# A change to a kernel

A Trainium2 kernel in raw Bass. Each change is traced through the code before it is run; then its result is given, and at the end why.

## The inputs

The reference program's inputs, by name, type and shape:

~~~text
L0_attn_x: float32 [2, 2048, 256]
L0_attn_Wqkv_w: float32 [768, 256]
L0_attn_Wqkv_b: float32 [768]
L0_attn_proj: float32 [24, 16]
L0_attn_out_w: float32 [256, 256]
L0_attn_out_b: float32 [256]
L0_ffn_cn_w1: float32 [256, 256]
L0_ffn_cn_b1: float32 [256]
L0_ffn_cn_w2: float32 [256, 128]
L0_ffn_cn_b2: float32 [128]
L0_ffn_cn_w3: float32 [128, 64]
L0_ffn_cn_b3: float32 [64]
L0_ffn_cn_w4: float32 [64, 1]
L0_ffn_cn_b4: float32 [1]
L0_ffn_gc_w1: float32 [256, 128]
L0_ffn_gc_b1: float32 [128]
L0_ffn_gc_w2: float32 [128, 64]
L0_ffn_gc_b2: float32 [64]
L0_ffn_gc_w3: float32 [64, 1]
L0_ffn_gc_b3: float32 [1]
L0_ffn_adaptive_range: float32 [1]
~~~

## The kernel

This version passes the check below. Parts that the changes do not touch are left out, as marked.

~~~python
from contextlib import ExitStack
from math import sqrt
import concourse.bass as bass
from concourse import mybir
ds = bass.ds
ALU = mybir.AluOpType
ACT = mybir.ActivationFunctionType
F32 = mybir.dt.float32
F16 = mybir.dt.float16
BF16 = mybir.dt.bfloat16
AX_X = mybir.AxisListType.X
P = 128
# ... lines 13 to 15 left out
def macaron_kernel(nc, x_in, wqkv, bqkv, proj, wout, bout, cn_w1, cn_b1, cn_w2, cn_b2, cn_w3, cn_b3,
                   cn_w4, cn_b4, gc_w1, gc_b1, gc_w2, gc_b2, gc_w3, gc_b3, adaptive_range, out):
    BATCH, SEQ, DM = x_in.shape
    NBLK = BATCH * SEQ // P
    BLK_B = SEQ // P
    HALVES = DM // P
# ... lines 22 to 30 left out
    with ExitStack() as keep:
        def sb(name, shape, dt, scope=keep):
            return scope.enter_context(nc.sbuf_tensor(name, shape, dt))
        def psum(name, shape, scope, dt=F32):
# ... lines 35 to 190 left out
        def ffn(name, first, last, weights=None):
# ... lines 192 to 620 left out
        HEADS, DH = 16, DM // 16
        FEAT = proj.shape[0]
        STRIP = 32
        PER_G = P // STRIP
        GROUPS = HEADS // PER_G
        HALF_HEADS = HEADS // 2
# ... lines 627 to 633 left out
        def first_ffn_and_attention():
            with ExitStack() as scope:
                wq_s = [sb(f"wq_s_{part}", [P, HALVES, HEADS * STRIP], F16, scope) for part in ("high", "low")]
                wk_s = [sb(f"wk_s_{part}", [P, HALVES, HEADS * STRIP], F16, scope) for part in ("high", "low")]
                w_vq = [sb(f"w_vq_{part}", [P, HALVES, 2 * DM], F16, scope) for part in ("high", "low")]
                w_qf = [sb(f"w_qf_{part}", [P, HALVES, HEADS * FEAT], F16, scope) for part in ("high", "low")]
# ... lines 640 to 648 left out
                penalty = sb("penalty", [P, NBLK + 1], F32, scope)
                has_prev = sb("has_prev", [P, NBLK + 1], F32, scope)
# ... lines 651 to 654 left out
                stair_own_l = sb("stair_own_l", [P, P], BF16, scope)
                stair_prev_l = sb("stair_prev_l", [P, P], BF16, scope)
                stair_own_r = sb("stair_own_r", [P, HEADS, P], BF16, scope)
                stair_prev_r = sb("stair_prev_r", [P, HEADS, P], BF16, scope)
                gmask = sb("gmask", [P, 2, P], BF16, scope)
                diag_strips = sb("diag_strips", [P, PER_G, STRIP], F32, scope)
                def attention_weights(scope):
# ... lines 662 to 665 left out
                    BANKS = 4
# ... lines 667 to 810 left out
                def key_features(outer):
                    TILES = NBLK // BLK_T
                    with ExitStack() as scope:
# ... lines 814 to 842 left out
                        with nc.Block() as block:
# ... lines 844 to 946 left out
                            def _(dve):
# ... lines 948 to 958 left out
                                def keys(n):
# ... lines 960 to 962 left out
                                    for q in range(2):
                                        own = slice(q * P // 2, (q + 1) * P // 2)
# ... lines 965 to 980 left out
                                steps = [0]
# ... lines 982 to 1003 left out
                                for b in range(BATCH):
                                    nc.vector.tensor_copy(
                                        kmax_tok[:, b * BLK_B:(b + 1) * BLK_B, :],
                                        ps_spread[:, b * HEADS:(b + 1) * HEADS].unsqueeze(1).broadcast_to([P, BLK_B, HEADS]))
# ... lines 1008 to 1022 stand in the diff
                        qf_tok = sb("qf_tok", [P, HEADS, FEAT], F32, scope)
                        qf_pad = sb("qf_pad", [P, HEADS, STRIP], F32, scope)
# ... lines 1025 to 1031 left out
                        kf_high = sb("kf_high", [P, RING, GROUPS, P], F16, scope)
# ... lines 1033 to 1049 stand in the diff
                        r_local = sb("r_local", [P, HEADS], F32, scope)
# ... lines 1051 to 1059 left out
                        ps_local = psum("ps_local", [P, GROUPS * P], scope)
                        ps_global = psum("ps_global", [P, GROUPS * P], scope)
                        def pair(item):
                            return pairs[item % 3]
                        PASSES = ((0, x_high), (1, x_high), (0, x_low))
                        def S(name):
                            return sem("a_" + name, scope)
                        cleared, cleared_dve = S("cleared"), S("cleared_dve")
# ... lines 1068 to 1074 stand in the diff
                        qf_exp_ready, qf_pad_ready = S("qf_exp_ready"), S("qf_pad_ready")
# ... lines 1076 to 1082 stand in the diff
                        max_turned, max_rows_ready, max_placed = S("max_turned"), S("max_rows_ready"), S("max_placed")
                        f_product, f_ready = S("f_product"), S("f_ready")
                        ks_product, p_ready = S("ks_product"), S("p_ready")
                        global_done, local_done = S("global_done"), S("local_done")
# ... lines 1087 to 1092 left out
                        def wait(eng, signal, count):
                            if not isinstance(count, int) or count > 0:
                                eng.wait_ge(signal, count)
                        def flat(v):
                            return v.rearrange("p a b -> p (a b)")
# ... lines 1098 to 1103 left out
                        with nc.Block() as block:
                            @block.gpsimd
                            def _(pool):
                                def low_x(f, par):
                                    pool.wait_ge(x_high_ready, f + 1)
                                    nc.gpsimd.tensor_tensor(x_low[:, par % 2, :, :], xn_ch[:, :, ds(f * P, P)],
                                                            x_high[:, par % 2, :, :], ALU.subtract).then_inc(x_ready, 1)
                                nc.gpsimd.memset(scaled_eps[:, :], FEATURE_EPS * FSCALE).then_inc(cleared, 1)
# ... lines 1112 to 1114 left out
                                last.then_inc(cleared, 1)
                                pool.wait_ge(cleared, 2)
                                nc.gpsimd.memset(v_ext[:, :, :, DH:DH + 1], 1.0).then_inc(cleared, 1)
                                def front(f, par):
                                    pool.wait_ge(kf32_ready, f + 1)
                                    pool.wait_ge(kf_high_ready, f + 1)
# ... lines 1121 to 1128 stand in the diff
                                                            ALU.subtract).then_inc(k_mix_ready, 1)
                                    pool.wait_ge(qf_max_ready, f + 1)
                                    nc.gpsimd.tensor_tensor(qf_tok[:, :, :], qf_tok[:, :, :],
# ... lines 1132 to 1141 stand in the diff
                                    x_row = x_tok[:, ds(n, 1), :].rearrange("p a c -> p (a c)")
                                    nc.gpsimd.tensor_tensor(x_row, x_row, b_o[:, :], ALU.add).then_inc(x_biased, 1)
# ... lines 1144 to 1149 left out
                            def _(sp):
                                def one_block(n, par):
                                    sp.wait_ge(max_rows_ready, n + 1)
                                    sp.dma_start(stair_own_r[0:1, :, :], max_rows[0:HEADS, :]).then_inc(max_placed, 16)
# ... lines 1154 to 1156 left out
                            def _(pe):
                                def queries_keys(f, par):
                                    pe.wait_ge(x_ready, f + 1)
                                    wait(pe, qs_max, GROUPS * (f - 1) + 1)
                                    dst = pair(3)
# ... lines 1162 to 1171 left out
                                def values(f, par):
                                    wait(pe, f_ready, 2 * GROUPS * (f - 1) + 2)
                                    dst = pair(8)
# ... lines 1175 to 1182 left out
                                def turn_features(f):
# ... lines 1184 to 1187 left out
                                    dst = pair(13)
# ... lines 1189 to 1191 left out
                                    for g in range(GROUPS):
                                        m = nc.tensor.transpose(dst[:, 1, g * P:(g + 1) * P], kf32[:, g, :], ident[:, :])
                                    m.then_inc(turned, 1)
# ... lines 1195 to 1201 stand in the diff
                                        wait(pe, p_ready, GROUPS * (n - 1) + 2)
                                    if g == 1:
                                        if isinstance(n, int) and n == 0:
                                            pe.wait_ge(kf_tok_ready, 1)
                                        wait(pe, p_ready, GROUPS * (n - 1) + 3)
                                    if g == 2:
                                        wait(pe, p_ready, GROUPS * n)
                                    if g == 3:
# ... lines 1210 to 1224 stand in the diff
                                    pe.wait_ge(penal_ready, n + 1)
                                    dst = pair(10)
                                    nc.tensor.transpose(dst[:, 1, :].bitcast(BF16)[0:2 * HEADS, 0:P],
                                                        neg_max[:, :, :].rearrange("p a h -> p (a h)"), ident16[:, :])\
                                        .then_inc(max_turned, 1)
                                    if isinstance(n, int) and n == 0:
                                        pe.wait_ge(cleared, 3)
                                    before = (par - 1) % RING
                                    for g in range(GROUPS):
                                        m = nc.tensor.matmul(dst[:, 0, g * P:(g + 1) * P],
                                                             kf_tok[:, before % 2, g * P:(g + 1) * P],
                                                             flat(v_ext[:, before, g * PER_G:(g + 1) * PER_G, :]),
                                                             start=True, stop=True)
                                    m.then_inc(inc_product, 1)
# ... lines 1239 to 1245 stand in the diff
                                        pe.wait_ge(qs_max, GROUPS * (n + 1))
# ... lines 1247 to 1249 left out
                                            pe.wait_ge(k32_ready, 2)
# ... lines 1251 to 1263 stand in the diff
                                    wait(pe, state_ready, n)
                                    if isinstance(n, int) and n == 0:
                                        pe.wait_ge(cleared, 3)
                                    for g in range(GROUPS):
                                        m = nc.tensor.matmul(ps_global[:, g * P:(g + 1) * P], state[:, g, :],
# ... lines 1269 to 1294 stand in the diff
                                    if g == 1:
                                        pe.wait_ge(f_ready, 2 * GROUPS * (n + 1))
                                    if g == 2:
                                        pe.wait_ge(kf_tok_ready, n + 2)
# ... lines 1299 to 1313 stand in the diff
                                    pe.wait_ge(k32_ready, n + 3)
                                    dst = pair(6)
# ... lines 1316 to 1320 left out
                                def turn_context(n, last=False):
# ... lines 1322 to 1324 left out
                                    dst = pair(11)
# ... lines 1326 to 1329 left out
                                def output_product(n):
                                    pe.wait_ge(ctx_ch_ready, n + 1)
                                    dst = pair(11)
# ... lines 1333 to 1339 left out
                                def one_block(n, par):
                                    tail = not (isinstance(n, int) and n == 0)
                                    nxt = (par + 1) % RING
# ... lines 1343 to 1349 left out
                                    if tail:
# ... lines 1351 to 1376 stand in the diff
                                dst = pair(6)
# ... lines 1378 to 1385 left out
                            def _(act):
# ... lines 1387 to 1395 left out
                                def key_exponentials(f):
# ... lines 1397 to 1402 left out
                                    if isinstance(f, int) and f == 0:
                                        act.wait_ge(cleared, 1)
                                    wait(act, kf_low_ready, f)
                                    wait(act, turned, f)
                                    nc.scalar.activation(kf32[:, :, :], log_blk[:, :, :], ACT.Identity,
# ... lines 1408 to 1416 stand in the diff
                                        .then_inc(k_lowhigh_ready, 1)
                                    act.wait_ge(kf32_ready, f + 1)
                                    wait(act, f_product, 2 * GROUPS * (f - 2))
                                    nc.scalar.activation(kf_high[:, par, :, :], kf32[:, :, :], ACT.Copy)\
                                        .then_inc(kf_high_ready, 1)
                                def query_squares(f):
                                    act.wait_ge(q_tok_ready, f + 1)
# ... lines 1424 to 1427 left out
                                def turned_features(f, par):
                                    act.wait_ge(turned, f + 1)
                                    wait(act, state_read, f - 1)
                                    dst = pair(13)
                                    nc.scalar.activation(flat(qf32[:, par % 2, :, :]), dst[:, 0, :], ACT.Copy)\
# ... lines 1433 to 1441 stand in the diff
                                    wait(act, y_product, n)
                                    nc.scalar.activation(flat(ctx_ch[:, :, :]), pair(11)[:, 0, 0:DM], ACT.Copy)\
# ... lines 1444 to 1447 left out
                                act.wait_ge(cleared, 3)
# ... lines 1449 to 1454 left out
                                def one_block(n, par):
                                    tail = not (isinstance(n, int) and n == 0)
                                    nxt = (par + 1) % RING
# ... lines 1458 to 1467 left out
                                    nc.scalar.activation(max_rows[:, :], pair(10)[:, 1, :].bitcast(BF16)[0:2 * HEADS, 0:P],
                                                         ACT.Copy).then_inc(max_rows_ready, 1)
                                    if tail:
                                        context_turned(n - 1)
                                    feature_exponentials(n + 1)
# ... lines 1473 to 1486 stand in the diff
                                act.wait_ge(log_loaded, 16 * (NBLK + 2))
                            @block.vector
                            def _(dve):
                                def queries_keys(f):
                                    src = pair(3)
                                    dve.wait_ge(qk_product, f + 1)
                                    wait(dve, q_low_ready, f)
                                    wait(dve, k_mix_ready, f)
                                    for which, bias, dst, ready in ((0, bq_s, q32, q32_ready), (1, bk_s, k32, k32_ready)):
                                        nc.vector.scalar_tensor_tensor(
                                            dst[:, :, :], src[:, which, :].rearrange("p (g q) -> p g q", q=P), 1.0 / WSCALE,
                                            bias[:, :].unsqueeze(2).broadcast_to([P, GROUPS, P]), ALU.mult, ALU.add)\
                                            .then_inc(ready, 1)
# ... lines 1500 to 1506 stand in the diff
                                                                   ALU.mult, ALU.add)\
# ... lines 1508 to 1517 left out
                                def feature_maxima(f, par):
# ... lines 1519 to 1521 left out
                                    nc.vector.tensor_reduce(q_norm[:, :], q_tok[:, :].rearrange("p (h d) -> p h d", d=DH), AX_X,
                                                            ALU.add).then_inc(q_norm_ready, 1)
                                    dve.wait_ge(q_norm_ready, f + 1)
                                    dve.wait_ge(qf_max_ready, f + 1)
                                    nc.vector.scalar_tensor_tensor(q_scale[:, :], q_norm[:, :], -SCALE / 2, qf_max[:, :],
                                                                   ALU.mult, ALU.add).then_inc(q_scale_ready, 1)
                                    dve.wait_ge(q_scale_ready, f + 1)
# ... lines 1529 to 1547 stand in the diff
                                    nc.vector.tensor_scalar(qf_pad[:, :, 0:FEAT], qf_tok[:, :, :], FEATURE_EPS, FSCALE,
                                                            ALU.add, ALU.mult).then_inc(qf_pad_ready, 1)
                                def maximum(n, par, g):
                                    dve.wait_ge(qs_product, GROUPS * n + g + 1)
# ... lines 1552 to 1567 stand in the diff
                                    nc.vector.tensor_scalar(neg_max[:, 0, :], row_top[:, :], -1.0, None, ALU.mult)\
                                        .then_inc(neg_max_ready, 1)
                                    dve.wait_ge(neg_max_ready, n + 1)
                                    nc.vector.tensor_scalar(neg_max[:, 1, :], neg_max[:, 0, :], penalty[:, ds(n, 1)], None,
                                                            ALU.add).then_inc(penal_ready, 1)
                                def lift_argument(n, par):
# ... lines 1574 to 1576 left out
                                    nc.vector.scalar_tensor_tensor(lift_arg[:, :], neg_max[:, 0, :], -1.0,
                                                                   g_scale[:, par % 2, :], ALU.mult, ALU.subtract)\
                                        .then_inc(lift_arg_ready, 1)
                                def masked_features(n, par, g):
# ... lines 1581 to 1594 stand in the diff
# ... lines 1595 to 1605 left out
                                def normalise(n, par):
                                    src = pair(6)
# ... lines 1608 to 1642 left out
                                def statistics(n):
# ... lines 1644 to 1650 stand in the diff
                                dve.wait_ge(cleared_dve, 1)
                                dve.wait_ge(cleared, 3)
# ... lines 1653 to 1662 stand in the diff
# ... lines 1663 to 1678 left out
# ... lines 1679 to 1686 stand in the diff
                                normalise(NBLK - 1, (NBLK - 1) % RING)
# ... lines 1688 to 1691 left out
                with ExitStack() as prep:
# ... lines 1693 to 1695 left out
                    with ExitStack() as early:
                        weights = attention_weights(early)
# ... lines 1698 to 1723 left out
~~~

## The check

Each version is built for the chip and then run in the instruction-level simulator with its race detector on. The run must end, and the outputs must be finite and agree with the reference within bounds. A version can fail by a data race, a semaphore race, a deadlock, NaN or inf, wrong values, a read of memory that it has not written, or a refusal by the build. The simulator fills memory that was never written with NaN and refuses most reads of bytes that still belong to an earlier tile. The race detector takes semaphore waits and drains, with what follows from them, as order. Queue order serves between TensorE's matmuls and transposes, except in the row-tile case below; on another engine it does not order a compute instruction's write after an earlier compute instruction's read, whatever the distance. It also counts as data races, when nothing orders them, two engines on one PSUM bank and 32-partition quadrant, reads included; two matmuls from different row tiles of one tiling mode into one bank and quadrant; and two Pool instructions in which different Q7 cores both read or both write the same 16 partitions, the cores being counted from each operand's start partition. A wait on an engine's compute instruction covers its earlier compute instructions. Most reads of SBUF or PSUM bytes last written under another tensor's name are refused, padding included.

## Change 1, to the kernel above

~~~diff
--- before.py
+++ after.py
@@ -1008,15 +1008,20 @@
                 def attention_blocks(outer):
                     RING = 4
                     FEATURE_ITEMS = (5, 7, 9, 12)
+                    ITEMS, ROWS, GS = 4, 2, 2
+                    def heads_of(item):
+                        half, rows = divmod(item, 2)
+                        return [(bank, gi, GS * half + gi, ROWS * rows + bank) for gi in range(GS) for bank in range(ROWS)]
+                    def strip(r):
+                        return slice(r * STRIP, (r + 1) * STRIP)
                     with ExitStack() as scope:
                         x_high = sb("x_high", [P, 2, HALVES, P], F16, scope)
                         x_low = sb("x_low", [P, 2, HALVES, P], F16, scope)
                         q32 = sb("q32", [P, GROUPS, P], F32, scope)
                         k32 = sb("k32", [P, GROUPS, P], F32, scope)
-                        q_high = sb("q_high", [P, GROUPS, P], F16, scope)
-                        q_low = sb("q_low", [P, GROUPS, P], F16, scope)
+                        q_parts = [sb(f"q_{part}", [P, 2, GROUPS, P], F16, scope) for part in ("high", "low")]
+                        q_high, q_low = q_parts
                         k_lowhigh = sb("k_lowhigh", [P, GROUPS, P], F16, scope)
-                        q_bd = sb("q_bd", [P, 2, 2, GROUPS, PER_G, P], F16, scope)
                         k_mix = sb("k_mix", [P, GROUPS, RING, P], F16, scope)
                         v_ext = sb("v_ext", [P, RING, HEADS, STRIP], F32, scope)
                         q_tok = sb("q_tok", [P, DM], F32, scope)
@@ -1033,17 +1038,16 @@
                         kf_low = sb("kf_low", [P, RING, GROUPS, P], F16, scope)
                         kf_tok = sb("kf_tok", [P, 2, HEADS * STRIP], F32, scope)
                         qf32 = sb("qf32", [P, 2, GROUPS, P], F32, scope)
-                        qf_high = sb("qf_high", [P, GROUPS, P], F16, scope)
-                        qf_low = sb("qf_low", [P, GROUPS, P], F16, scope)
-                        qf_bd = sb("qf_bd", [P, 2, 1, GROUPS, PER_G, P], F16, scope)
-                        block_max = sb("block_max", [P, GROUPS, PER_G, 2], F32, scope)
+                        qf_parts = [sb(f"qf_{part}", [P, 2, GROUPS, P], F16, scope) for part in ("high", "low")]
+                        qf_high, qf_low = qf_parts
+                        block_max = sb("block_max", [P, GS, PER_G, GS, 2], F32, scope)
                         row_top = sb("row_top", [P, HEADS], F32, scope)
                         neg_max = sb("neg_max", [P, 2, HEADS], BF16, scope)
                         max_rows = sb("max_rows", [2 * HEADS, P], BF16, scope)
                         lift_arg = sb("lift_arg", [P, HEADS], F32, scope)
                         lift_exp = sb("lift_exp", [P, 2, HEADS], F32, scope)
-                        probs = sb("probs", [P, 2, 2, PER_G, P], F32, scope)
-                        feats = sb("feats", [P, 2, 2, PER_G, P], F32, scope)
+                        probs = sb("probs", [P, ITEMS, ROWS, GS, 2, P], F32, scope)
+                        feats = sb("feats", [P, ITEMS, ROWS, GS, 2, P], F32, scope)
                         state = sb("kv_state", [P, GROUPS, P], F32, scope)
                         state_inc = sb("kv_state_inc", [P, GROUPS, P], F32, scope)
                         sums = sb("sums", [P, 2, GROUPS * P], F32, scope)
@@ -1068,7 +1072,7 @@
                         x_high_ready, x_ready = S("x_high_ready"), S("x_ready")
                         qk_product, q32_ready, k32_ready = S("qk_product"), S("q32_ready"), S("k32_ready")
                         q_high_ready, k_lowhigh_ready = S("q_high_ready"), S("k_lowhigh_ready")
-                        q_low_ready, k_mix_ready, q_bd_ready = S("q_low_ready"), S("k_mix_ready"), S("q_bd_ready")
+                        q_low_ready, k_mix_ready = S("q_low_ready"), S("k_mix_ready")
                         vq_product, v_ready, q_tok_ready, qf_ready = S("vq_product"), S("v_ready"), S("q_tok_ready"), S("qf_ready")
                         q_sq_ready, q_norm_ready, qf_max_ready, qf_shifted = S("q_sq_ready"), S("q_norm_ready"), S("qf_max_ready"), S("qf_shifted")
                         q_scale_ready, g_scale_ready = S("q_scale_ready"), S("g_scale_ready")
@@ -1076,7 +1080,7 @@
                         log_loaded = S("log_loaded")
                         kf_exp_ready, kf32_ready, kf_high_ready, kf_low_ready = S("kf_exp_ready"), S("kf32_ready"), S("kf_high_ready"), S("kf_low_ready")
                         turned, qf32_ready, kf_tok_ready = S("turned"), S("qf32_ready"), S("kf_tok_ready")
-                        qf_high_ready, qf_low_ready, qf_bd_ready = S("qf_high_ready"), S("qf_low_ready"), S("qf_bd_ready")
+                        qf_high_ready, qf_low_ready = S("qf_high_ready"), S("qf_low_ready")
                         qs_product, qs_max = S("qs_product"), S("qs_max")
                         row_top_ready, neg_max_ready, penal_ready = S("row_top_ready"), S("neg_max_ready"), S("penal_ready")
                         lift_arg_ready, lift_exp_ready = S("lift_arg_ready"), S("lift_exp_ready")
@@ -1121,8 +1125,9 @@
                                     nc.gpsimd.tensor_tensor(kf_low[:, par, :, :], kf32[:, :, :], kf_high[:, par, :, :],
                                                             ALU.subtract).then_inc(kf_low_ready, 1)
                                     pool.wait_ge(q_high_ready, f + 1)
-                                    wait(pool, q_bd_ready, 2 * f)
-                                    nc.gpsimd.tensor_tensor(q_low[:, :, :], q32[:, :, :], q_high[:, :, :], ALU.subtract)\
+                                    wait(pool, ks_product, GROUPS * (f - 1))
+                                    nc.gpsimd.tensor_tensor(q_low[:, par % 2, :, :], q32[:, :, :], q_high[:, par % 2, :, :],
+                                                            ALU.subtract)\
                                         .then_inc(q_low_ready, 1)
                                     pool.wait_ge(k_lowhigh_ready, f + 1)
                                     nc.gpsimd.tensor_tensor(k_mix[:, :, par, :], k32[:, :, :], k_lowhigh[:, :, :],
@@ -1132,10 +1137,10 @@
                                                             qf_max[:, :].unsqueeze(2).broadcast_to([P, HEADS, FEAT]),
                                                             ALU.subtract).then_inc(qf_shifted, 1)
                                     pool.wait_ge(qf_high_ready, f + 1)
-                                    wait(pool, qf_bd_ready, 2 * f)
-                                    nc.gpsimd.tensor_tensor(qf_low[:, :, :], qf32[:, par % 2, :, :], qf_high[:, :, :],
+                                    wait(pool, f_product, 2 * GROUPS * (f - 1))
+                                    nc.gpsimd.tensor_tensor(qf_low[:, par % 2, :, :], qf32[:, par % 2, :, :],
+                                                            qf_high[:, par % 2, :, :],
                                                             ALU.subtract).then_inc(qf_low_ready, 1)
-                                nc.gpsimd.memset(qf_bd[:, :, :, :, :, :], 0.0).then_inc(cleared, 1)
                                 pool.wait_ge(cleared_dve, 1)
                                 front(0, 0)
                                 def output_bias(n):
@@ -1195,7 +1200,7 @@
                                 def query_scores(n, par, g):
                                     item = g if g < 3 else 4
                                     if g == 0:
-                                        pe.wait_ge(q_bd_ready, 2 * n + 2)
+                                        pe.wait_ge(q_high_ready, n + 1)
                                         pe.wait_ge(k_mix_ready, n + 1)
                                         if isinstance(n, int) and n == 0:
                                             pe.wait_ge(qf_ready, 1)
@@ -1210,15 +1215,16 @@
                                         pe.wait_ge(qs_max, GROUPS * n + 2)
                                     dst = pair(item)
                                     order, keys = key_pair(par)
-                                    for bank in range(2):
+                                    for bank in range(ROWS):
                                         nc.tensor.matmul(dst[:, bank, :], ident16[:, :],
                                                          mask_q[:, order, :, :].rearrange("p s k -> p (s k)").unsqueeze(1)
-                                                         .broadcast_to([P, 2, 2 * P]),
+                                                         .broadcast_to([P, GS, 2 * P]),
                                                          start=True, stop=False)
-                                        for h in range(2):
-                                            m = nc.tensor.matmul(dst[:, bank, h * 2 * P:(h + 1) * 2 * P],
-                                                                 q_bd[:, 0, par % 2, g, 2 * bank + h, :],
-                                                                 k_mix[:, g, keys, :], start=False, stop=(h == 1))
+                                    for bank, gi, group, r in heads_of(g):
+                                        m = nc.tensor.matmul(dst[:, bank, gi * 2 * P:(gi + 1) * 2 * P],
+                                                             q_high[strip(r), par % 2, group, :],
+                                                             k_mix[strip(r), group, keys, :], start=False,
+                                                             stop=(gi == GS - 1))
                                     m.then_inc(qs_product, 1)
                                 def maxima_state(n, par):
                                     pe.wait_ge(f_ready, 2 * GROUPS * n + 4)
@@ -1239,7 +1245,8 @@
                                 def feature_scores(n, par, g):
                                     item = FEATURE_ITEMS[g]
                                     if g == 0:
-                                        pe.wait_ge(qf_bd_ready, 2 * n + 2)
+                                        pe.wait_ge(qf_high_ready, n + 1)
+                                        pe.wait_ge(qf_low_ready, n + 1)
                                         pe.wait_ge(kf_low_ready, n + 1)
                                         pe.wait_ge(qs_max, GROUPS * n + 3)
                                     if g == 1:
@@ -1251,13 +1258,18 @@
                                     if g == 3:
                                         pe.wait_ge(f_ready, 2 * GROUPS * n + 6)
                                     dst = pair(item)
+                                    parts = ((kf_high, qf_high), (kf_high, qf_low), (kf_low, qf_high))
                                     for side in range(2):
                                         at = (par - side) % RING
-                                        parts = ((kf_high, 0), (kf_high, 1), (kf_low, 0))
-                                        for i, (kf, part) in enumerate(parts):
-                                            m = nc.tensor.matmul(dst[:, side, :], kf[:, at, g, :],
-                                                                 flat(qf_bd[:, part, 0, g, :, :]),
-                                                                 start=(i == 0), stop=(i == 2))
+                                        for gi in range(GS):
+                                            for i, (kf, qf) in enumerate(parts):
+                                                for bank, of, group, r in heads_of(g):
+                                                    if of == gi:
+                                                        m = nc.tensor.matmul(
+                                                            dst[:, bank, (2 * gi + side) * P:(2 * gi + side + 1) * P],
+                                                            kf[strip(r), at, group, :], qf[strip(r), par % 2, group, :],
+                                                            start=(side == 0 and gi == 0 and i == 0),
+                                                            stop=(side == 1 and gi == GS - 1 and i == 2))
                                         m.then_inc(f_product, 1)
                                 def state_part(n, par):
                                     wait(pe, sums_ready, 2 * n)
@@ -1269,26 +1281,30 @@
                                                              qf32[:, par % 2, g, :], start=(g == 0), stop=False,
                                                              skip_group_check=True)
                                     m.then_inc(state_read, 1)
-                                def weighted(n, par, g, bank, weights, ready, done, unit, first):
-                                    pe.wait_ge(ready, unit * (GROUPS * n + g + 1))
-                                    if g == 0:
+                                def weighted(n, par, half, bank, weights, ready, done, unit, first):
+                                    pe.wait_ge(ready, unit * (GROUPS * n + 2 * half + 2))
+                                    if half == 0:
                                         pe.wait_ge(v_ready, n + 1)
-                                    for side in range(2):
-                                        at = (par - side) % RING
-                                        for h in range(PER_G):
-                                            m = nc.tensor.matmul(bank[h * STRIP:(h + 1) * STRIP, g * P:(g + 1) * P],
-                                                                 v_ext[:, at, g * PER_G + h, :], weights[:, g % 2, side, h, :],
-                                                                 start=(first and side == 0), stop=(side == 1),
-                                                                 skip_group_check=True)
+                                    for gi in range(GS):
+                                        g = GS * half + gi
+                                        for side in range(2):
+                                            at = (par - side) % RING
+                                            for r in range(PER_G):
+                                                m = nc.tensor.matmul(bank[strip(r), g * P:(g + 1) * P],
+                                                                     v_ext[:, at, g * PER_G + r, :],
+                                                                     weights[:, 2 * half + r // ROWS, r % ROWS, gi, side, :],
+                                                                     start=(first and side == 0), stop=(side == 1),
+                                                                     skip_group_check=True)
                                     m.then_inc(done, 1)
-                                def weighted_features(n, par, g):
-                                    weighted(n, par, g, ps_global, feats, f_ready, global_done, 2, False)
-                                def weighted_probs(n, par, g):
-                                    weighted(n, par, g, ps_local, probs, p_ready, local_done, 1, True)
+                                def weighted_features(n, par, half):
+                                    weighted(n, par, half, ps_global, feats, f_ready, global_done, 2, False)
+                                def weighted_probs(n, par, half):
+                                    weighted(n, par, half, ps_local, probs, p_ready, local_done, 1, True)
                                 def key_scores(n, par, g):
                                     item = 14 + g
                                     if g == 0:
                                         pe.wait_ge(max_placed, 32 * (n + 1))
+                                        pe.wait_ge(q_low_ready, n + 1)
                                         wait(pe, y_ready, n)
                                         if isinstance(n, int) and n == 0:
                                             pe.wait_ge(qf_ready, 2)
@@ -1299,15 +1315,26 @@
                                     if g == 3:
                                         pe.wait_ge(p_ready, GROUPS * n + 1)
                                     dst = pair(item)
-                                    for side, (left, right) in enumerate(((stair_own_l, stair_own_r),
-                                                                          (stair_prev_l, stair_prev_r))):
+                                    half, rows = divmod(g, 2)
+                                    for bank in range(ROWS):
+                                        for side, (left, right) in enumerate(((stair_own_l, stair_own_r),
+                                                                              (stair_prev_l, stair_prev_r))):
+                                            steps = right[:, :, :].rearrange("p (g r) q -> p g r q", r=PER_G)
+                                            nc.tensor.matmul(
+                                                dst[:, bank, :].rearrange("p (g s q) -> p g s q", s=2, q=P)[:, :, side, :],
+                                                left[:, :], steps[:, GS * half:GS * (half + 1), ROWS * rows + bank, :],
+                                                start=(side == 0), stop=False)
+                                    for side in range(2):
                                         at = (par - side) % RING
-                                        nc.tensor.matmul(dst[:, side, :], left[:, :], flat(right[:, g * PER_G:(g + 1) * PER_G, :]),
-                                                         start=True, stop=False)
-                                        for part in range(2):
-                                            m = nc.tensor.matmul(dst[:, side, :], k_mix[:, g, at, :],
-                                                                 flat(q_bd[:, part, par % 2, g, :, :]), start=False,
-                                                                 stop=(part == 1))
+                                        for gi in range(GS):
+                                            for q in q_parts:
+                                                for bank, of, group, r in heads_of(g):
+                                                    if of == gi:
+                                                        m = nc.tensor.matmul(
+                                                            dst[:, bank, (2 * gi + side) * P:(2 * gi + side + 1) * P],
+                                                            k_mix[strip(r), group, at, :], q[strip(r), par % 2, group, :],
+                                                            start=False,
+                                                            stop=(side == 1 and gi == GS - 1 and q is q_low))
                                     m.then_inc(ks_product, 1)
                                 def turn_sums(n):
                                     pe.wait_ge(sums_ready, 2 * n + 2)
@@ -1351,26 +1378,22 @@
                                         turn_sums(n - 1)
                                     feature_scores(n, par, 1)
                                     values(n + 1, nxt)
-                                    weighted_features(n, par, 0)
                                     feature_scores(n, par, 2)
                                     maxima_state(n, par)
-                                    weighted_features(n, par, 1)
+                                    weighted_features(n, par, 0)
                                     if tail:
                                         turn_context(n - 1)
                                     feature_scores(n, par, 3)
                                     if tail:
                                         output_product(n - 1)
-                                    weighted_features(n, par, 2)
                                     turn_features(n + 1)
                                     key_scores(n, par, 0)
                                     key_scores(n, par, 1)
+                                    weighted_features(n, par, 1)
+                                    key_scores(n, par, 2)
                                     weighted_probs(n, par, 0)
-                                    key_scores(n, par, 2)
+                                    key_scores(n, par, 3)
                                     weighted_probs(n, par, 1)
-                                    key_scores(n, par, 3)
-                                    weighted_features(n, par, 3)
-                                    weighted_probs(n, par, 2)
-                                    weighted_probs(n, par, 3)
                                 scheduled(pe, one_block)
                                 pe.wait_ge(p_ready, GROUPS * NBLK)
                                 pe.wait_ge(sums_ready, 2 * NBLK)
@@ -1408,9 +1431,9 @@
                                                          bias=scaled_eps[:, 0:1], scale=FSCALE).then_inc(kf32_ready, 1)
                                 def splits(f, par):
                                     act.wait_ge(q32_ready, f + 1)
-                                    wait(act, q_bd_ready, 2 * f)
-                                    wait(act, q_low_ready, f)
-                                    nc.scalar.activation(q_high[:, :, :], q32[:, :, :], ACT.Copy).then_inc(q_high_ready, 1)
+                                    wait(act, ks_product, GROUPS * (f - 1))
+                                    wait(act, q_low_ready, f - 1)
+                                    nc.scalar.activation(q_high[:, par % 2, :, :], q32[:, :, :], ACT.Copy).then_inc(q_high_ready, 1)
                                     act.wait_ge(k32_ready, f + 1)
                                     wait(act, k_mix_ready, f)
                                     nc.scalar.activation(k_lowhigh[:, :, :], k32[:, :, :], ACT.Copy, scale=low_rows[:, 0:1])\
@@ -1433,9 +1456,9 @@
                                         .then_inc(qf32_ready, 1)
                                     nc.scalar.activation(kf_tok[:, par % 2, :], dst[:, 1, :], ACT.Copy).then_inc(kf_tok_ready, 1)
                                     act.wait_ge(qf32_ready, f + 1)
-                                    wait(act, qf_bd_ready, 2 * f)
-                                    wait(act, qf_low_ready, f)
-                                    nc.scalar.activation(qf_high[:, :, :], qf32[:, par % 2, :, :], ACT.Copy)\
+                                    wait(act, f_product, 2 * GROUPS * (f - 1))
+                                    wait(act, qf_low_ready, f - 1)
+                                    nc.scalar.activation(qf_high[:, par % 2, :, :], qf32[:, par % 2, :, :], ACT.Copy)\
                                         .then_inc(qf_high_ready, 1)
                                 def context_turned(n):
                                     act.wait_ge(ctx_turned, n + 1)
@@ -1473,14 +1496,14 @@
                                     turned_features(n + 1, nxt)
                                     for g in range(GROUPS):
                                         act.wait_ge(ks_product, GROUPS * n + g + 1)
-                                        wait(act, local_done, GROUPS * n + g - 1)
-                                        nc.scalar.activation(probs[:, g % 2, :, :, :].rearrange("p s h q -> p (s h q)"),
+                                        wait(act, local_done, 2 * n - 1 + g // 2)
+                                        nc.scalar.activation(probs[:, g, :, :, :, :].rearrange("p b g s q -> p (b g s q)"),
                                                              pair(14 + g)[:, :, :].rearrange("p s c -> p (s c)"), ACT.Exp)\
                                             .then_inc(p_ready, 1)
                                     wait(act, sums_turned, n)
-                                    act.wait_ge(global_done, GROUPS * (n + 1))
+                                    act.wait_ge(global_done, 2 * (n + 1))
                                     nc.scalar.activation(sums[:, 1, :], ps_global[:, :], ACT.Copy).then_inc(sums_ready, 1)
-                                    act.wait_ge(local_done, GROUPS * (n + 1))
+                                    act.wait_ge(local_done, 2 * (n + 1))
                                     nc.scalar.activation(sums[:, 0, :], ps_local[:, :], ACT.Copy).then_inc(sums_ready, 1)
                                 scheduled(act, one_block)
                                 context_turned(NBLK - 1)
@@ -1500,7 +1523,7 @@
                                 def values(f, par):
                                     src = pair(8)
                                     dve.wait_ge(vq_product, f + 1)
-                                    wait(dve, local_done, GROUPS * (f - 2))
+                                    wait(dve, local_done, 2 * (f - 2))
                                     nc.vector.scalar_tensor_tensor(v_ext[:, par, :, 0:DH],
                                                                    src[:, 0, 0:DM].rearrange("p (h d) -> p h d", d=DH), 1.0 / WSCALE,
                                                                    b_vq[:, 0:DM].rearrange("p (h d) -> p h d", d=DH),
@@ -1529,19 +1552,6 @@
                                     nc.vector.tensor_tensor(g_scale[:, par % 2, :], q_scale[:, :],
                                                             kmax_tok[:, ds(f, 1), :].rearrange("p a h -> p (a h)"), ALU.add)\
                                         .then_inc(g_scale_ready, 1)
-                                def place(f, slot, bd, high, low, high_ready, low_ready, placed):
-                                    for part, src, ready in ((0, high, high_ready), (1, low, low_ready)):
-                                        dve.wait_ge(ready, f + 1)
-                                        for r in range(PER_G):
-                                            rows = slice(r * STRIP, (r + 1) * STRIP)
-                                            c = nc.vector.tensor_copy(bd[rows, part, slot, :, r, :], src[rows, :, :])
-                                        c.then_inc(placed, 1)
-                                def place_queries(f, par):
-                                    wait(dve, ks_product, GROUPS * (f - 1))
-                                    place(f, par % 2, q_bd, q_high, q_low, q_high_ready, q_low_ready, q_bd_ready)
-                                def place_features(f, par):
-                                    wait(dve, f_product, 2 * GROUPS * f)
-                                    place(f, 0, qf_bd, qf_high, qf_low, qf_high_ready, qf_low_ready, qf_bd_ready)
                                 def pad_features(f):
                                     dve.wait_ge(qf_exp_ready, f + 1)
                                     wait(dve, turned, f)
@@ -1552,16 +1562,17 @@
                                     if g == 0:
                                         wait(dve, row_top_ready, n)
                                     nc.vector.tensor_reduce(
-                                        block_max[:, g, :, :],
+                                        block_max[:, g // 2, ROWS * (g % 2):ROWS * (g % 2 + 1), :, :].rearrange("p b g s -> p (b g s)"),
                                         pair(g if g < 3 else 4)[:, :, :].rearrange("p b (h s k) -> p (b h s) k", h=2, s=2),
                                         AX_X, ALU.max).then_inc(qs_max, 1)
                                 def maxima(n, par):
                                     order, _ = key_pair(par)
                                     own, prev = 1 - order, order
-                                    bm = block_max[:, :, :, :].rearrange("p g h s -> p (g h) s")
+                                    bm = block_max[:, :, :, :, :]
+                                    top = row_top[:, :].rearrange("p (h g r) -> p h r g", g=GS, r=PER_G)
                                     dve.wait_ge(qs_max, GROUPS * (n + 1))
-                                    nc.vector.scalar_tensor_tensor(row_top[:, :], bm[:, :, prev], penalty[:, ds(n, 1)],
-                                                                   bm[:, :, own], ALU.add, ALU.max).then_inc(row_top_ready, 1)
+                                    nc.vector.scalar_tensor_tensor(top, bm[:, :, :, :, prev], penalty[:, ds(n, 1)],
+                                                                   bm[:, :, :, :, own], ALU.add, ALU.max).then_inc(row_top_ready, 1)
                                     dve.wait_ge(row_top_ready, n + 1)
                                     wait(dve, max_turned, n)
                                     wait(dve, lift_arg_ready, n)
@@ -1581,14 +1592,15 @@
                                     src = pair(FEATURE_ITEMS[g])
                                     for side in range(2):
                                         dve.wait_ge(f_product, 2 * (GROUPS * n + g) + side + 1)
-                                        wait(dve, global_done, GROUPS * n + g - 1)
-                                        s = src[:, side, :].rearrange("p (h q) -> p h q", q=P)
+                                        wait(dve, global_done, 2 * n - 1 + g // 2)
+                                        s = src[:, :, :].rearrange("p b (g s q) -> p (b g) s q", s=2, q=P)[:, :, side, :]
+                                        into = feats[:, g, :, :, :, :].rearrange("p b g s q -> p (b g) s q")[:, :, side, :]
                                         mask = gmask[:, side:side + 1, :].broadcast_to([P, PER_G, P])
                                         if side == 0:
-                                            m = nc.vector.tensor_tensor(feats[:, g % 2, side, :, :], s, mask, ALU.mult)
+                                            m = nc.vector.tensor_tensor(into, s, mask, ALU.mult)
                                         else:
-                                            m = nc.vector.scalar_tensor_tensor(feats[:, g % 2, side, :, :], s,
-                                                                               has_prev[:, ds(n, 1)], mask, ALU.mult, ALU.mult)
+                                            m = nc.vector.scalar_tensor_tensor(into, s, has_prev[:, ds(n, 1)], mask,
+                                                                               ALU.mult, ALU.mult)
                                         m.then_inc(f_ready, 1)
                                 def state_increment(n):
                                     src = pair(10)[:, 0, :]
@@ -1644,7 +1656,7 @@
                                     dve.wait_ge(y_ready, n + 1)
                                     nc.vector.bn_stats(stats[:, ds(n, 1), :].rearrange("p a c -> p (a c)"),
                                                        x_tok[:, ds(n, 1), :].rearrange("p a c -> p (a c)"))
-                                for view in (q_bd[:, :, :, :, :, :], k_mix[:, :, RING - 1, :], kf_high[:, RING - 1, :, :],
+                                for view in (k_mix[:, :, RING - 1, :], kf_high[:, RING - 1, :, :],
                                              kf_low[:, RING - 1, :, :]):
                                     last = nc.vector.memset(view, 0.0)
                                 last.then_inc(cleared_dve, 1)
@@ -1653,10 +1665,7 @@
                                 queries_keys(0)
                                 values(0, 0)
                                 feature_maxima(0, 0)
-                                place_queries(0, 0)
                                 pad_features(0)
-                                dve.wait_ge(cleared, 4)
-                                place_features(0, 0)
                                 def one_block(n, par):
                                     tail = not (isinstance(n, int) and n == 0)
                                     nxt = (par + 1) % RING
@@ -1679,8 +1688,6 @@
                                     if tail:
                                         add_output(n - 1)
                                     masked_features(n, par, 3)
-                                    place_queries(n + 1, nxt)
-                                    place_features(n + 1, nxt)
                                     if tail:
                                         statistics(n - 1)
                                 scheduled(dve, one_block)
~~~

### Trace

1. The hunks in order.
- Constants and helpers `ITEMS, ROWS, GS = 4, 2, 2`, `heads_of` and `strip`. `q_bd` goes; `q_high` and `q_low` gain two slots.
- `qf_bd` goes; `qf_high` and `qf_low` gain two slots. `block_max`, `probs` and `feats` are reshaped.
- Semaphores `q_bd_ready` and `qf_bd_ready` go.
- Pool: `q_low` and `qf_low` slots and waits; the `qf_bd` memset, and its increment of `cleared`, go.
- PE `query_scores`: 32-row strips instead of block-diagonal operands.
- PE `feature_scores`: strips, and a new placement of sides in the two banks.
- PE `weighted*`: two halves in place of four groups, `probs`/`feats` indexing.
- PE `key_scores`: stair matmuls and strips; the order in `one_block`.
- ACT: `splits`, `turned_features`, the exponentials, counts of `local_done` and `global_done`.
- DVE: `values` count, `place*` removed, `maximum`, `maxima`, `masked_features`, the memset list, the prologue.

2. `heads_of`, by hand. Item 0: half 0, rows 0, giving (bank 0, gi 0, group 0, r 0), (1, 0, 0, 1), (0, 1, 1, 0), (1, 1, 1, 1). Item 3: half 1, rows 1, giving groups 2 and 3 with r 2 in bank 0 and r 3 in bank 1. Do two row tiles meet in one bank? Within an item, bank 0 holds only r = 2*rows and bank 1 only r = 2*rows+1. The identity and stair matmuls use all 128 rows, a different tiling mode. No meeting inside an item.

3. `query_scores` accumulation. The mask matmul writes all 512 columns of each bank with `start=True`; the strips then add at `gi*2*P`, 256 columns each. `q_bd` used part 0 only here, which is the high part, so `q_high[strip(r), par % 2, group, :]` contracts the same rows. `pe.wait_ge(q_high_ready, n + 1)` supplies the writer. Closed.

4. Slot reuse for the query parts. For f = 2, slot 0 was last read in block 0. ACT and Pool both use `wait(..., ks_product, GROUPS * (f - 1))` = 4, the end of block 0's key scores, which follow its query scores on PE. ACT also has `q_low_ready` ≥ f - 1 = 1, so Pool's read of slot 0 is over. `key_scores` gains `pe.wait_ge(q_low_ready, n + 1)`. For `qf_high` and `qf_low`, f = 2 gives `f_product` ≥ 8, all of block 0. These close.

5. `feats` and `probs` reuse. At n = 1, g = 0: `2 * n - 1 + g // 2` = 1, which is half 0 of block 0, the reader of items 0 and 1. At g = 2 it is 2, which is half 1. `weighted` half 0 waits for `unit * (4n + 2)`, items 0 and 1; half 1 waits for 4n + 4. The index `2 * half + r // ROWS, r % ROWS, gi` matches item, bank and group. `v_ext` waits `local_done` ≥ 2*(f-2), fewer than the four RING slots would need. The counts close.

6. `maxima`: head is group*4 + r with group = 2*half + gi, and `(h g r) -> p h r g` matches `block_max[half, r, gi]`. `cleared` now ends at 3, and the only wait for 4 is removed with the memset it covered.

7. `feature_scores` flags. Bank 0 starts at side 0, gi 0, i 0, clearing the bank's bits. Columns 256, 128 and 384 then begin without a start. The Trainium skill's PSUM page describes this idiom: later groups in disjoint columns find clear bits and overwrite. The sums are therefore right. `skip_group_check=True` appears elsewhere and not here; how the group check judges this is not printed.

8. Who reads those banks, and when? Before the change, side went to `dst[:, side, :]`, so side 0 filled bank 0 and side 1 bank 1. Now the output is `dst[:, bank, (2 * gi + side) * P:...]` for bank 0 and 1, in both sides. The signal is still given once a side: `m.then_inc(f_product, 1)` at the end of each turn of `for side`. Take n = 0, g = 0: item 5, pair 2. After side 0's 12 matmuls `f_product` becomes 1; side 1's 12 matmuls then write columns 128-255 and 384-511 of both banks, and `f_product` becomes 2.

9. The DVE side: `dve.wait_ge(f_product, 2 * (GROUPS * n + g) + side + 1)` asks for 1 at side 0. It then reads `src[:, :, :]` rearranged, `[:, :, side, :]`, which takes columns 0-127 and 256-383 of both banks over all 128 partitions. PE's side 1 writes to those banks and quadrants may run during that read. Are they held back anywhere? Inside the side loop PE waits on nothing, and all of `feature_scores`' waits stand before the loop. Does `wait(dve, global_done, ...)` help? At n = 0, g = 0 it is -1, so it is skipped.

10. Could an earlier DVE wait already cover side 1? At n = 0 there is no tail work, and PE goes to `feature_scores(n, par, 1)` and then `values`. `values` for f = 1 waits for `f_ready` ≥ 2, both sides of this item's masked features, so `vq_product` cannot precede them. The `f_product` wait of g = 1 belongs to a later call. The DVE block body at 1663 to 1678 is left out, but no printed signal between the end of side 1 and `values` precedes the side-0 read. The columns are disjoint, yet the Trainium skill's PSUM page says a collision goes by bank and quadrant, not by address, with a TensorE write against a VectorE read included.

11. `key_scores` puts sides together likewise, but `ks_product` is incremented once, after both sides, so ACT's read of both banks is ordered. `query_scores` also increments once, and `maximum` waits for it.

12. Weighed: values, slots and counts hold up. The fault is side 1 of `feature_scores` against the side-0 read in `masked_features`, unordered already at block 0, item 0, whatever the schedule. A refusal by the group check remains a smaller possibility. The forecast is a PSUM bank conflict reported as a data race.

Verdict before the run: it fails with a data race (chance of passing: 5 in 100).

### Result

The version was refused by the build.

~~~text
AssertionError: scalar_tensor_tensor: out lowers to [[16, 128], [8, 2], [1, 4], [4, 2]], which has 3 free dimensions of more than one element; the compiler back end takes at most two besides the partition dimension (contiguous dimensions merge: slice or rearrange the operand so that they do, or issue one scalar_tensor_tensor per outer index) (the compiler back end: "ScalarTensorTensor instruction requires 2D or 3D inputs")
  line 1693, in _: scheduled(dve, one_block)
  line 1104, in scheduled: one_block(par, par)
  line 1676, in one_block: maxima(n, par)
  line 1574, in maxima: nc.vector.scalar_tensor_tensor(top, bm[:, :, :, :, prev], penalty[:, ds(n, 1)],
~~~

## Trying a fix

The message refuses `scalar_tensor_tensor` in `maxima`. Its `[[16, 128], [8, 2], [1, 4], [4, 2]]` describes `out`, the new `top`: head `h*8 + g*4 + r` walked as h, r, g. Steps 8, 1, 4 do not merge, giving three free dimensions where two are allowed. `bm[..., prev]` and `bm[..., own]` merge; the permuted `top` set the fault off. A repair can use one instruction per half, leaving r and g, with `row_top_ready` raised once, after the second. Permuting the inputs instead would only move the third dimension. The other changed `scalar_tensor_tensor`, in `masked_features`, merges bank and gi and has two. The refusal also hid step 9's race: DVE accepts `side + 1` while PE's side 1 still writes both banks, so DVE must wait for both sides' increments.

~~~diff
--- before.py
+++ after.py
@@ -1572,6 +1572,9 @@
                                     top = row_top[:, :].rearrange("p (h g r) -> p h r g", g=GS, r=PER_G)
                                     dve.wait_ge(qs_max, GROUPS * (n + 1))
-                                    nc.vector.scalar_tensor_tensor(top, bm[:, :, :, :, prev], penalty[:, ds(n, 1)],
-                                                                   bm[:, :, :, :, own], ALU.add, ALU.max).then_inc(row_top_ready, 1)
+                                    for half in range(2):
+                                        m = nc.vector.scalar_tensor_tensor(top[:, half, :, :], bm[:, half, :, :, prev],
+                                                                           penalty[:, ds(n, 1)], bm[:, half, :, :, own],
+                                                                           ALU.add, ALU.max)
+                                    m.then_inc(row_top_ready, 1)
                                     dve.wait_ge(row_top_ready, n + 1)
                                     wait(dve, max_turned, n)
@@ -1592,5 +1595,5 @@
                                     src = pair(FEATURE_ITEMS[g])
                                     for side in range(2):
-                                        dve.wait_ge(f_product, 2 * (GROUPS * n + g) + side + 1)
+                                        dve.wait_ge(f_product, 2 * (GROUPS * n + g) + 2)
                                         wait(dve, global_done, 2 * n - 1 + g // 2)
                                         s = src[:, :, :].rearrange("p b (g s q) -> p (b g) s q", s=2, q=P)[:, :, side, :]
~~~

Each half's output is `[1, 4], [4, 2]` and each input `[4, 4], [2, 2]`: two free dimensions. The semaphore still rises once a block, and its wait covers both halves. DVE now reads a feature pair only after PE's last write to it; PE waits on nothing between the sides, so no deadlock arises. What remains is the group check on the single `start` per bank, and orders that rest on left-out lines. Passing is the likelier outcome. Chance of passing: 77 in 100.

The patched version passed the check.

Each input's `[4, 4], [2, 2]` merges further, to `[2, 8]`, which is one free dimension; only the output has two. The run confirms that the build accepts `maxima` by halves and that the patched version passes; it was not run on a chip. The `f_product` hunk was not tested alone, so the run does not prove that it was needed. The patch cures the refusal and orders side 0's read after both sides' writes. It gives up masking side 0 while PE computes side 1, and takes a second instruction in `maxima`.

## Why change 1 failed

Two neighbouring dimensions of nonzero step merge when the outer step equals the inner step times the inner count; for r over g that product is 4 x 2, for h over r it is 1 x 4, and neither matches. Before the change `row_top[:, :]` was contiguous and `bm` merged group and head.

For the second fault the rule is bank and quadrant, as step 10 has it. Earlier, `dst[:, side, :]` gave each side its own bank.

On a chip. The build refuses this version, so no program exists and nothing reaches a chip.

The trace in hindsight. Step 6 went wrong. It checked that `(h g r) -> p h r g` puts each head where it belongs, and assumed that a correct mapping is a legal operand. Step 12 considered a refusal only through the group check on `feature_scores`; the patched version keeps those `start` and `stop` flags and passes. Its forecast of a reported data race missed the refusal, which comes before any simulation.

Step 5 says the `v_ext` wait asks for fewer than the slots need. It asks for exactly enough: `2 * (f - 2)` covers blocks through f - 3, the last to read value block f - 4, as the previous side.

The bank conflict of steps 8 to 10 was not run here, as the build stopped first and the try mended both places at once, yet the printed lines support it.

To carry over. When a change alters the layout or the view of a buffer that a `scalar_tensor_tensor` reads or writes, write out step and count for each operand, merge neighbours of nonzero step where the outer step equals inner step times count, and check that at most two free dimensions of more than one element remain, apart from checking that the indices match.
